# Moving the transposed top probability row block from the Vector engine's quadrant layout to the PE operand layout: direct SBUF-to-SBUF copies with per-head semaphores in place of a DRAM bounce

A Trainium2 kernel in raw Bass, reviewed for correctness before it was run.

## The reference

~~~python
import numpy as np
import jax
import jax.numpy as jnp
def _softmax(x, axis=-1):
    return jax.nn.softmax(x, axis=axis)
def _gelu(x):
    return jax.nn.gelu(x, approximate=True)
def _silu(x):
    return jax.nn.silu(x)
def _sigmoid(x):
    return jax.nn.sigmoid(x)
def _layernorm(x, axis=-1, eps=1e-05):
    m = jnp.mean(x, axis=axis, keepdims=True)
    v = jnp.var(x, axis=axis, keepdims=True)
    return (x - m) / jnp.sqrt(v + eps)
def _scatter_add(tgt, idx, src, axis=0):
    return tgt.at[idx].add(src)
def _segment_sum(src, seg, n):
    return jax.ops.segment_sum(src, seg, n)
kernel_name = 'mk_adaln_d1_jaxref_r8_9622e4'
def setup_inputs(seed: int=0):
    np.random.seed(seed)
    _w = jnp.asarray
    def _L0_attn_setup():
        import jax, jax.numpy as jnp
        import numpy as np
        HEADS, HEAD_SIZE, FREQS, MAX_PERIOD = (16, 64, 32, 1250)
        D_MODEL = 128
        NEG_INF = -1000000000.0
        def sinusoid_embedding(seq_len, frequencies, max_period):
            pos = np.arange(seq_len, dtype=np.float64)[:, None]
            idx = np.arange(frequencies)[None, :]
            inv_freq = max_period ** (-(idx // 2 * 2) / frequencies)
            angle = pos * inv_freq
            table = np.where(idx % 2 == 0, np.sin(angle), np.cos(angle))
            return table.astype(np.float32)
        def relative_causal(scores):
            L = scores.shape[-1]
            d = jnp.clip(jnp.arange(L)[:, None] - jnp.arange(L)[None, :], 0, L - 1)
            return jnp.take_along_axis(scores, d[None, None, :, :], axis=-1)
        key = jax.random.key(seed)
        ks = jax.random.split(key, 4)
        u = np.sqrt(3.0)
        inp = jax.random.normal(ks[0], (2, 256, D_MODEL), dtype=jnp.float32)
        qkv = jax.random.uniform(ks[1], (D_MODEL, 3, HEADS, HEAD_SIZE), jnp.float32, -u, u)
        q_bias = jnp.zeros((HEADS, HEAD_SIZE), jnp.float32)
        positional = jax.random.uniform(ks[2], (FREQS, HEADS, HEAD_SIZE), jnp.float32, -u, u)
        out_kernel = jax.random.uniform(ks[3], (HEADS * HEAD_SIZE, D_MODEL), jnp.float32, -u, u)
        out_bias = jnp.zeros((D_MODEL,), jnp.float32)
        return {'input': inp, 'qkv': qkv, 'q_bias': q_bias, 'positional': positional, 'out_kernel': out_kernel, 'out_bias': out_bias}
    _L0_attn_in = _L0_attn_setup()
    def _L0_ffn_setup():
        import jax, jax.numpy as jnp
        import numpy as np
        B, S, D, H, E = (8, 256, 128, 512, 16)
        key = jax.random.key(seed)
        ks = jax.random.split(key, 4)
        sd = 1.0 / np.sqrt(D).astype(np.float32)
        sh = 1.0 / np.sqrt(H).astype(np.float32)
        return {'x': jax.random.normal(ks[0], (B, S, D), jnp.float32), 'Wg': jax.random.normal(ks[1], (D, E), jnp.float32) * sd, 'bg': jnp.zeros((E,), jnp.float32), 'W1': jax.random.normal(ks[2], (E, D, H), jnp.float32) * sd, 'b1': jnp.zeros((E, H), jnp.float32), 'W2': jax.random.normal(ks[3], (E, H, D), jnp.float32) * sh, 'b2': jnp.zeros((E, D), jnp.float32)}
    _L0_ffn_in = _L0_ffn_setup()
    _L0_c = _w((lambda *s: np.random.randn(*s).astype(np.float32) * 0.05)(8, 128))
    _L0_wmod = _w((lambda *s: np.random.randn(*s).astype(np.float32) * 0.05)(128, 6 * 128) * 128 ** (-0.5))
    _d = {'L0_attn_input': _L0_attn_in['input'], 'L0_attn_qkv': _L0_attn_in['qkv'], 'L0_attn_q_bias': _L0_attn_in['q_bias'], 'L0_attn_positional': _L0_attn_in['positional'], 'L0_attn_out_kernel': _L0_attn_in['out_kernel'], 'L0_attn_out_bias': _L0_attn_in['out_bias'], 'L0_ffn_Wg': _L0_ffn_in['Wg'], 'L0_ffn_bg': _L0_ffn_in['bg'], 'L0_ffn_W1': _L0_ffn_in['W1'], 'L0_ffn_b1': _L0_ffn_in['b1'], 'L0_ffn_W2': _L0_ffn_in['W2'], 'L0_ffn_b2': _L0_ffn_in['b2'], 'L0_c': _L0_c, 'L0_wmod': _L0_wmod}
    _x0 = _d['L0_attn_input']
    _d['L0_attn_input'] = jax.random.normal(jax.random.fold_in(jax.random.key(seed), 1), (8, 512, 128), dtype=_x0.dtype)
    del _x0
    return _d
def reference(L0_attn_input, L0_attn_qkv, L0_attn_q_bias, L0_attn_positional, L0_attn_out_kernel, L0_attn_out_bias, L0_ffn_Wg, L0_ffn_bg, L0_ffn_W1, L0_ffn_b1, L0_ffn_W2, L0_ffn_b2, L0_c, L0_wmod):
    def _L0_attn_ref(input, qkv, q_bias, positional, out_kernel, out_bias):
        import jax, jax.numpy as jnp
        import numpy as np
        HEADS, HEAD_SIZE, FREQS, MAX_PERIOD = (16, 64, 32, 1250)
        D_MODEL = 128
        NEG_INF = -1000000000.0
        def sinusoid_embedding(seq_len, frequencies, max_period):
            pos = np.arange(seq_len, dtype=np.float64)[:, None]
            idx = np.arange(frequencies)[None, :]
            inv_freq = max_period ** (-(idx // 2 * 2) / frequencies)
            angle = pos * inv_freq
            table = np.where(idx % 2 == 0, np.sin(angle), np.cos(angle))
            return table.astype(np.float32)
        def relative_causal(scores):
            L = scores.shape[-1]
            d = jnp.clip(jnp.arange(L)[:, None] - jnp.arange(L)[None, :], 0, L - 1)
            return jnp.take_along_axis(scores, d[None, None, :, :], axis=-1)
        b, s, x = input.shape
        n, h = (HEADS, HEAD_SIZE)
        w = qkv * (3.0 * x * h * n) ** (-0.25)
        q, k, v = jnp.einsum('bsx,xAnh->Abnsh', input, w)
        q = q + q_bias[:, None, :]
        a = jnp.einsum('bnqh,bnkh->bnqk', q, k) * h ** (-0.5)
        sins = jnp.asarray(np.sqrt(2.0) * sinusoid_embedding(s, FREQS, MAX_PERIOD))
        emb = jnp.einsum('sf,fnh->nsh', sins, positional * FREQS ** (-0.5))
        pos_scores = jnp.einsum('bnqh,nvh->bnqv', q, emb) * h ** (-0.5)
        a = a + relative_causal(pos_scores)
        mask = jnp.tril(jnp.ones((s, s), dtype=bool))
        a = jax.nn.softmax(jnp.where(mask, a, NEG_INF), axis=-1)
        o = jnp.einsum('bnqk,bnkh->bqnh', a, v).reshape(b, s, n * h)
        fan_in, fan_out = out_kernel.shape
        out = o @ (out_kernel * (fan_in * fan_out) ** (-0.25)) + out_bias
        return out
    def _L0_ffn_ref(x, Wg, bg, W1, b1, W2, b2):
        import jax, jax.numpy as jnp
        import numpy as np
        B, S, D, H, E = (8, 256, 128, 512, 16)
        d = x.shape[-1]
        xf = x.reshape(-1, d)
        n_tok = xf.shape[0]
        n_exp = Wg.shape[1]
        cap = -(-n_tok // n_exp)
        score = jax.nn.softmax(xf @ Wg + bg, axis=-1)
        gate = jnp.max(score, axis=-1)
        idx = jnp.argmax(score, axis=-1)
        onehot = jax.nn.one_hot(idx, n_exp, dtype=jnp.int32)
        pos = jnp.sum((jnp.cumsum(onehot, axis=0) - 1) * onehot, axis=-1)
        keep = pos < cap
        safe_pos = jnp.where(keep, pos, cap - 1)
        buf = jnp.zeros((n_exp, cap, d), x.dtype).at[idx, safe_pos].add(jnp.where(keep[:, None], xf, 0.0))
        h = jax.nn.relu(jnp.einsum('ecd,edh->ech', buf, W1) + b1[:, None, :])
        y = jnp.einsum('ech,ehd->ecd', h, W2) + b2[:, None, :]
        out = y[idx, safe_pos] * gate[:, None]
        out = jnp.where(keep[:, None], out, 0.0)
        return out.reshape(x.shape)
    x = L0_attn_input
    mod = (_silu(L0_c) @ L0_wmod).reshape(L0_c.shape[0], 6, 1, -1)
    sa, ca, ga, sb, cb, gb = (mod[:, 0], mod[:, 1], mod[:, 2], mod[:, 3], mod[:, 4], mod[:, 5])
    ga = (2 * (ga >= 0) - 1) * jnp.maximum(jnp.abs(ga), 0.25)
    gb = (2 * (gb >= 0) - 1) * jnp.maximum(jnp.abs(gb), 0.25)
    h = _layernorm(x, axis=-1) * (1 + ca) + sa
    x = x + ga * _L0_attn_ref(h, L0_attn_qkv, L0_attn_q_bias, L0_attn_positional, L0_attn_out_kernel, L0_attn_out_bias)
    h = _layernorm(x, axis=-1) * (1 + cb) + sb
    x = x + gb * _L0_ffn_ref(h, L0_ffn_Wg, L0_ffn_bg, L0_ffn_W1, L0_ffn_b1, L0_ffn_W2, L0_ffn_b2)
    return x
_drawn_inputs = setup_inputs
def setup_inputs(seed=0):
    import zlib
    import numpy as np
    out = dict(_drawn_inputs(seed))
    spreads = {'L0_attn_q_bias': (0.0, 0.8),
     'L0_attn_out_bias': (0.0, 0.32),
     'L0_ffn_bg': (0.0, 0.466),
     'L0_ffn_b1': (0.0, 0.8),
     'L0_ffn_b2': (0.0, 0.8)}
    factors = {'L0_attn_positional': 8.0}
    for name, (base, spread) in spreads.items():
        noise = np.random.default_rng([zlib.crc32(name.encode()), seed]).standard_normal(out[name].shape)
        drawn = base * np.exp(spread * noise) if base else spread * noise
        out[name] = jnp.asarray(drawn.astype(out[name].dtype))
    for name, factor in factors.items():
        out[name] = (out[name] * factor).astype(out[name].dtype)
    return out
~~~

## The kernel before

This version passed the check below.

Parts that the change does not touch are left out, as marked.

~~~python
from contextlib import ExitStack
import numpy as np
import concourse.bass as bass
from concourse import mybir
F32 = mybir.dt.float32
F32R = mybir.dt.float32r
BF16 = mybir.dt.bfloat16
U32 = mybir.dt.uint32
ALU = mybir.AluOpType
ACT = mybir.ActivationFunctionType
AX = mybir.AxisListType
P = 128
B, S, D = 8, 512, 128
HEADS, HD, FREQS = 16, 64, 32
PAIRS = HEADS // 2
NJ = B * PAIRS
TILES = B * S // P
QT = S // P
E, FF = 16, 512
CAP = B * S // E
NB = FF // P
ST = CAP // P
EPS = 1e-5
C_QKV = (3.0 * D * HD * HEADS) ** -0.25
C_OUT = (HEADS * HD * D) ** -0.25
NEG = -1e30
BIG = 3e38
WP = 2 * P + P
RW = 3 * D + 1
NOWHERE = 8 * B * S
GW = [S, 384, 384]
NSLOT = 5
EARLY = 3
LAGGING = 5
GROUPS = [[(q, 0) for q in range(4)], [(q, 1) for q in range(1, 4)], [(2, 2), (3, 2), (3, 3)]]
QOFF = [0, 128, 384, 768]
ROFF = [None, 0, 384, 640]
TOP = QT - 1
PAIRED = [[(0, 0), (1, 0), (2, 0)], [(1, 1), (2, 1), (2, 2)]]
LOFF = [0, 384, 640]
QUAD = 32
PW = 1280
V_FIRST = [(0, 0), (0, 3), (0, 1), (0, 2)]
V_OF = [(0, 0, 3)] + [(0, 1, t) for t in range(4)] + [(1, 0, t) for t in range(3)]
WALL = 3 * P + 2 * FREQS
KLO = 1
XHAT_FIRST = [(2, 1), (2, 3), (2, 6), (3, 2)]
TURN = [0, 1, 2, 4]
ORDER = [3, 2, 1, 0]
def program(nc, x_d, xt_d, wall_d, wv_d, cols_d, wo_d, bo_d, wg_d, bg_d, w1_d, w2_d, b2_d, wmod_d,
            consts_d, ktab_d, iota_d, out_d):
    ctx = ExitStack()
    with ctx:
        def sb(name, shape, dt=F32):
            return ctx.enter_context(nc.sbuf_tensor(name, shape, dt))
        def sem(name):
            return ctx.enter_context(nc.semaphore(name))
# ... lines 58 to 116 left out
        qx = sb("qx", [P, 2, S])
        qhi = sb("qhi", [P, 2, S - P], F32R)
        qlo = sb("qlo", [P, 2, S - P], F32R)
        kx = sb("kx", [P, 2, P])
        khi = sb("khi", [P, 2, S], F32R)
        klo = sb("klo", [P, 2, S], F32R)
        v = sb("v", [P, 2, QT, S])
        srow = sb("srow", [P, 4, S])
        nmax = sb("nmax", [P, 2, 8])
        sums = sb("sums", [P, 2, 8])
        rsum = sb("rsum", [P, 2, 8])
        prob = sb("prob", [P, 2, 2, PW])
        pt = sb("pt", [P, 2, 2 * 3 * P])
        quads = [raw[:, 8 * NB * D:8 * NB * D + S], wmod[:, 0:4, :].rearrange("p a d -> p (a d)")]
        top = sb("top", [P, 3, S])
        ohi = sb("ohi", [P, S], F32R)
        olo = sb("olo", [P, S], F32R)
        w1 = raw[:, 0:8 * NB * D].rearrange("p (r n d) -> p r n d", r=8, n=NB)
        w2 = prob[:, :, :, :].rearrange("p a b w -> p (a b w)")[:, 0:8 * NB * D] \
            .rearrange("p (r n d) -> p r n d", r=8, n=NB)
        w1hi, w1lo = (t[:, :, :].rearrange("p a w -> p (a w)")[:, 0:2 * NB * P]
                      .rearrange("p (i n d) -> p i n d", i=2, n=NB) for t in (whi, wlo))
        xhi, xlo = (t[:, :, 0:CAP] for t in (hhi, hlo))
        b2 = v[:, 0, :, :].rearrange("p t s -> p (t s)").rearrange("p (e d) -> p e d", e=E)
        xf = x[:, :, :].rearrange("p t d -> p (t d)")
        slots = xf[:, 0:NSLOT * ST * RW].rearrange("p (a t w) -> p a t w", a=NSLOT, t=ST)
        hid = srow[:, :, :].rearrange("p k s -> p (k s)").rearrange("p (a n c) -> p a n c", a=2, n=NB)
        ye = [row[:, 0:2, 0:D], row[:, 2:4, 0:D], xh[:, 0:2, :], xh[:, 2:4, :]]
        iota = qx[:, :, :].rearrange("p h s -> p (h s)")[:, 0:EARLY * CAP]
        onehot = [v[:, 1, :, 0:CAP], wvhi[:, :].rearrange("p (q c) -> p q c", c=CAP),
                  wvlo[:, :].rearrange("p (q c) -> p q c", c=CAP)]
        h2hi, h2lo = (t[:, :].rearrange("p (t d) -> p t d", d=D) for t in (vhi, vlo))
        yidx = sb("yidx", [P, 4, ST], U32)
        bank = [ctx.enter_context(nc.psum_tensor(f"bank{i}", [P, 512], F32)) for i in range(8)]
        scb, trb, prb, otb, opb = bank[0:2], bank[2:4], bank[4:6], bank[6], bank[7]
        free = [*trb, *prb, *scb]
        xtb = prb[1]
        half_o = [otb, scb[1]]
        V_INTO = [opb, prb[1], trb[0], trb[1]]
        xbuf = nc.dram_tensor("xbuf", [E * CAP, RW], F32).ap()
        moved = nc.dram_tensor("moved", [2, P, S], F32).ap()
        mod_dram = nc.dram_tensor("mod_rows", [B, 3 * D], F32).ap()
        names = ("ident vd consts open small wall0 wall1 wall2 w_v ktab kxt wlq x0 x1 wmod wmodb misc b2 wo zero "
                 "e_silu silu wg_mm bias klt klp flp x0b xr va0 rs0 xn0 t_x0 hn0 vh0 ql0 whp modR xtl xtb bga scr csum wgc fhi flo whi wlo wlo_k mod_mm modT mev mrow modb gates "
                 "rst1 rs1 xn t_x hn vhi vlo hld wv qh ql kl kt wos ol x2t t_a t_s nmr "
                 "sc tt ex rc nm nt tq put got tr evA evB pv oe qp qe kp ke vp ve op "
                 "dch pch va1 va2 x2 rst2 rs2 xh h2a h2 lt le lg lge lm lex oh gate gg pre prx idx scat filled x2st "
                 "xlh iota oneh h2h h2l lim nml tok xl0 xl1 xl2 xl3 xl4 thr w0 w1 w2 w3 w4 w5 w6 w7 w1h w1l tx xt xl hm hr ym y yi ysc0 ysc1 ysc2 ysc3").split()
        s = {n: sem("s_" + n) for n in names}
        class Chain:
            def __init__(self, eng, semaphore):
                self.eng, self.sem, self.n = eng, semaphore, 0
            def __call__(self, ins):
                self.n += 1
                ins.then_inc(self.sem, 1)
                self.eng.wait_ge(self.sem, self.n)
        def wait(eng, name, value):
            if value > 0:
                eng.wait_ge(s[name], value)
        def waits(eng, *pairs):
            for name, value in pairs:
                wait(eng, name, value)
        def batches(turn):
            for b in range(B):
                turn(b, b == 0, b == B - 1)
        def q_cols(a0, a1, h):
            return (slice(None), slice(a0, a1), slice(h * P, h * P + HD))
        def q_raw(a0, a1, h):
            return (slice(None), slice(a0, a1), slice(h * HD, (h + 1) * HD))
        def g_of(tile, a0, a1):
            return tile[:, a0:a1, 0:2 * P].rearrange("p a (h c) -> p a h c", h=2)[:, :, :, HD:P]
        def g_mm(a0, a1):
            i = a0 // 4
            into = (scb[1] if a0 == 0 else trb[0], opb)[i]
            return into[:, (a0 - 4 * i) * P:(a1 - 4 * i) * P].rearrange("p (a h w) -> p a h w", h=2, w=HD)
        def b_mm(a0):
            return (prb[1] if a0 == 0 else otb)[HD:P, 480:496].rearrange("p (h a) -> p h a", h=2)
        def one(tile, b, *rest):
            return tile[(slice(None), bass.ds(b, 1)) + rest]
        lmax, esum, gate, emax, where, late, tmp1, tmp2 = (rsm[:, i, :] for i in range(8))
        def top_of(par, h):
            return top[:, 2 if h else par, :]
        def group_last(h, g):
            return top[:, 1 + h, :] if g == 0 else pt[:, h, ROFF[g]:ROFF[g] + GW[g]]
        def rows_last(h, k, c0, c1):
            return top[:, 1 + h, c0:c1] if k == 0 else pt[:, h, ROFF[k] + c0 - k * P:ROFF[k] + c1 - k * P]
# ... lines 203 to 206 left out
        def _(sp):
# ... lines 208 to 210 left out
            sp.dma_start(wall[:, 0:1, :], wall_d[:, 0:1, :]).then_inc(s["wall0"], 16)
            sp.dma_start(h2T[HD:P, :], ktab_d).then_inc(s["ktab"], 16)
            sp.dma_start(consts[:, 512:], consts_d[:, 128:]).then_inc(s["consts"], 16)
            for h in range(2):
                sp.dma_start(kx[HD:P, h, :], ktab_d[:, 0:P]).then_inc(s["kxt"], 16)
            sp.dma_start(wmod[:, 2:6, :], wmod_d.rearrange("p (a b) -> p a b", a=6)[:, 2:6, :]).then_inc(s["wmodb"], 16)
            sp.dma_start(wall[:, 1:4, :], wall_d[:, 1:4, :]).then_inc(s["wall1"], 16)
            sp.dma_start(wv, wv_d).then_inc(s["w_v"], 16)
            sp.dma_start(wall[:, 4:PAIRS, :], wall_d[:, 4:PAIRS, :]).then_inc(s["wall2"], 16)
            sp.dma_start(bo[:, :], bo_d.rearrange("(p a) -> p a", a=1)).then_inc(s["misc"], 16)
            sp.dma_start(wg[:, :], wg_d).then_inc(s["misc"], 16)
            sp.dma_start(bg[:, :], bg_d.rearrange("(a n) -> a n", a=1).to_broadcast([P, E])).then_inc(s["misc"], 16)
            sp.dma_start(x[:, QT:2 * QT, :], x_d[:, QT:2 * QT, :]).then_inc(s["x1"], 16)
            sp.dma_start(wo[:, :, :], wo_d).then_inc(s["wo"], 16)
            sp.dma_start(x[:, 2 * QT:TILES, :], x_d[:, 2 * QT:TILES, :]).then_inc(s["xr"], 16)
            out_v = out_d.rearrange("b (t p) d -> p b t d", p=P)
            def load_w1(e, slot):
                sp.dma_start(w1[:, slot, :, :], w1_d[e].rearrange("p (n d) -> p n d", n=NB))\
                    .then_inc(s[f"w{slot}"], 16)
            def load_w2(e, slot):
                sp.dma_start(w2[:, slot, :, :], w2_d[e])\
                    .then_inc(s[f"w{slot}"], 16)
            def rows(e):
                sp.dma_start(slots[:, e % NSLOT, :, :], xbuf.rearrange("(e t p) w -> e p t w", p=P, t=ST)[e])\
                    .then_inc(s[f"xl{e % NSLOT}"], 16)
            def rows_of(e):
                return xbuf.rearrange("(e t p) w -> e p t w", p=P, t=ST)[e]
            def early_rows(e):
                sp.dma_start(slots[:, e, :, 0:D], rows_of(e)[:, :, 0:D]).then_inc(s["xlh"], 16)
            def other_columns(e):
                sp.dma_start(slots[:, e, :, D:RW], rows_of(e)[:, :, D:RW]).then_inc(s[f"xl{e}"], 16)
            def xt_of(n):
                sp.dma_start(h2T[:, :], xt_d[:, n * S:(n + 1) * S]).then_inc(s["xtl"], 16)
            def store(b):
                p = b - 1
                sp.wait_ge(s["x2"], b)
                sp.dma_start(out_v[:, bass.ds(p, 1), :, :].rearrange("p a t d -> p (a t) d"),
                             row[:, :, D:2 * D]).then_inc(s["x2st"], 16)
            def move_quads(j, par, h):
                sp.wait_ge(s["tq"], 2 * j + h + 1)
                wait(sp, "got", 32 * j)
                sp.dma_start(moved[h], quads[h]).then_inc(s["put"], 16)
                sp.wait_ge(s["put"], 16 * (2 * j + h + 1))
                wait(sp, "pv", j - 1 + h)
                sp.dma_start(top_of(par, h).rearrange("p (i w) -> p i w", i=4),
                             moved[h].rearrange("(i k) (c w) -> (k c) i w", i=4, c=4)).then_inc(s["got"], 16)
            def open_rows(r0, r1):
                for r in range(r0, r1):
                    sp.dma_start(xbuf.rearrange("(p r) w -> p r w", p=P)[:, r:r + 1, :],
                                 fill[:, None, :]).then_inc(s["filled"], 16)
            def mod_rows():
                sp.wait_ge(s["gates"], 2)
                sp.dma_start(mod_dram, mrow[:, :, :].rearrange("p a d -> p (a d)")).then_inc(s["mrow"], 16)
            def mod_spread(n):
                sp.wait_ge(s["mrow"], 16)
                sp.dma_start(modb[:, n, :, :].rearrange("p a d -> p (a d)"),
                             mod_dram[n:n + 1, :].to_broadcast([P, 3 * D])).then_inc(s["modb"], 16)
            def weights_free():
                sp.wait_ge(s["flo"], 1)
                sp.wait_ge(s["flp"], 2)
                sp.wait_ge(s["wlo_k"], 2)
                sp.wait_ge(s["wlo"], 2)
                sp.wait_ge(s["wlq"], 4)
                sp.wait_ge(s["wv"], 3)
                sp.wait_ge(s["wg_mm"], 6)
                sp.wait_ge(s["vp"], 5)
            def between(b, a):
                if b == 0 and a in (2, 3, 4):
                    open_rows(4 * (a - 2), 4 * (a - 1))
                if (b, a) == (0, 5):
                    mod_rows()
                if (b, a) == (0, 6):
                    for n in range(4):
                        mod_spread(n)
                if (b, a) == (0, 7):
                    for n in range(4, B):
                        mod_spread(n)
                if b == 1 and a < 5:
                    open_rows(12 + 4 * a, 16 + 4 * a)
                if b > 0 and a == 1:
                    store(b)
                if b > 0 and a == 3:
                    sp.wait_ge(s["lt"], b)
                    xt_of(b)
                if (b, a) == (2, 0):
                    weights_free()
# ... lines 297 to 310 left out
            for e in range(EARLY):
                early_rows(e)
            sp.wait_ge(s["pv"], NJ)
            sp.dma_start(iota, iota_d.to_broadcast([P, EARLY * CAP])).then_inc(s["iota"], 16)
            for e in range(8):
# ... lines 316 to 334 left out
        def _(gp):
# ... lines 336 to 419 left out
            def scatter(b, tiles):
                waits(gp, ("filled", 16 * 32), ("gg", b), ("h2", b), ("thr", b), ("idx", b), ("x2st", 16 * b))
                for t in tiles:
                    gp.indirect_dma_start(out=xbuf, out_offset=bass.IndirectOffsetOnAxis(ap=sidx[:, t:t + 1], axis=0),
                                          in_=row[:, t, :], in_offset=None,
                                          bounds_check=last_row, oob_is_err=False).then_inc(s["scat"], 16)
# ... lines 426 to 428 left out
            def divide(j, par, h, *others):
                waits(gp, ("pch", 1), ("rc", 2 * j + h + 1), *others)
                for q in (TOP, 2, 1, 0):
                    part = prob[:, par, h, QOFF[q]:QOFF[q] + P * (q + 1)]
                    end = gp.tensor_scalar(part, part, rsum[:, par, 4 * h + q:4 * h + q + 1], 1.0,
                                           ALU.mult, ALU.mult)
                    if q == TOP:
                        end.then_inc(s["nt"], 1)
                end.then_inc(s["nm"], 1)
            def turn(b, first, last):
                for a in range(PAIRS):
# ... lines 440 to 502 left out
            def expert(e, r):
                gp.wait_ge(s["yi"], e + 1)
                for t in range(ST):
                    gp.wait_ge(s["y"], ST * e + t + 1)
                    gp.indirect_dma_start(out=out_d.rearrange("b s d -> (b s) d"),
                                          out_offset=bass.IndirectOffsetOnAxis(ap=yidx[:, r, t:t + 1], axis=0),
                                          in_=ye[r][:, t, :], in_offset=None,
                                          bounds_check=last_token, oob_is_err=False).then_inc(s[f"ysc{r}"], 16)
# ... lines 511 to 517 left out
        def _(act):
# ... lines 519 to 550 left out
            def normed(n):
                act.wait_ge(s["t_x"], n + 1)
                wait(act, "vlo", n)
                act.activation(hn[:, :], xtb[:, :], ACT.Identity, bias=modT[:, 0, bass.ds(n, 1)],
                               scale=modT[:, 1, bass.ds(n, 1)]).then_inc(s["hn"], 1)
            def high(n):
                act.wait_ge(s["hn"], n + 1)
                wait(act, "vp", 8 * n)
                wait(act, "hld", 2 * n)
                act.activation(vhi[:, :], hn[:, :], ACT.Copy).then_inc(s["vhi"], 1)
            def evac_k(j, h, source=prb[0]):
                act.wait_ge(s["kp"], j + 1)
                act.activation(khi[0:HD, h, :], source[h * HD:(h + 1) * HD, :], ACT.Copy, scale=C_QKV)
                act.activation(kx[0:HD, h, :], source[h * HD:(h + 1) * HD, 0:P], ACT.Copy, scale=C_QKV)\
                    .then_inc(s["ke"], 1)
            def high_q(j, h):
                act.wait_ge(s["qe"], 2 * j + h + 1)
                act.activation(qhi[:, h, :], qx[:, h, P:S], ACT.Copy).then_inc(s["qh"], 1)
            def evac_v(n, source, g, t, tiles=1):
                act.wait_ge(s["vp"], n)
                act.activation(v[:, g, t, :], source[:, :], ACT.Copy).then_inc(s["ve"], tiles)
            def high_wv():
                act.wait_ge(s["w_v"], 16)
# ... lines 574 to 588 left out
            def exps(j, par, k):
                h, q = k // QT, ORDER[k % QT]
                act.wait_ge(s["tt"], 8 * j + k + 1)
                act.activation(prob[:, par, h, QOFF[q]:QOFF[q] + P * (q + 1)], srow[:, k % 4, 0:P * (q + 1)],
                               ACT.Exp, bias=nmax[:, par, k:k + 1], scale=-1.0,
                               accum_out=sums[:, par, 4 * h + q:4 * h + q + 1]).then_inc(s["ex"], 1)
            def evac_pt(j, i):
                act.wait_ge(s["tr"], 4 * j + i + 1)
                h, g = divmod(i, 2)
                act.activation(pt[:, h, LOFF[g]:LOFF[g] + 3 * P], trb[i % 2][:, 0:3 * P], ACT.Copy)\
                    .then_inc(s["evB"], 1)
            def evac_last(i, source):
                act.wait_ge(s["tr"], 4 * (NJ - 1) + i + 1)
                h, g = divmod(i, 3)
                act.activation(group_last(h, g), source[:, 0:GW[g]], ACT.Copy)\
                    .then_inc(s["evB"], 1)
            def evac_o(j):
                act.wait_ge(s["pv"], j + 1)
                act.activation(ohi[:, :], otb[:, :], ACT.Copy, scale=C_QKV * C_OUT).then_inc(s["oe"], 1)
            def token_rows(b):
                act.wait_ge(s["t_a"], b)
                wait(act, "scat", 64 * (b - 1))
                act.activation(row[:, :, D:2 * D], xtb[:, :].rearrange("p (t d) -> p t d", t=QT), ACT.Copy)\
                    .then_inc(s["x2"], 1)
# ... lines 613 to 693 left out
            for i in range(2):
                half = slice(i * S // 2, (i + 1) * S // 2)
                high_w1(i, 16)
                act.wait_ge(s["pv"], NJ + i)
                act.activation(ohi[:, half], half_o[i][:, half], ACT.Copy, scale=C_QKV * C_OUT).then_inc(s["oe"], 1)
            token_rows(B)
            xhat_last()
# ... lines 701 to 721 left out
        def _(pe):
# ... lines 723 to 769 left out
            def first_products():
# ... lines 771 to 786 left out
                pe.wait_ge(s["vlo"], 1)
                k_of(whi, vlo[:, :], 2).then_inc(s["kp"], 1)
                q_of(0, whi, vlo[:, :], 2).then_inc(s["qp"], 1)
                q_of(1, whi, vlo[:, :], 2).then_inc(s["qp"], 1)
            first_products()
            pe.wait_ge(s["wmodb"], 16)
# ... lines 793 to 796 left out
            def project(out, a, cols, n, name):
# ... lines 798 to 803 left out
                last.then_inc(s[name], 1)
            def project_q(j, n, a, h, ve=0):
                if h == 0:
                    if j > 1:
# ... lines 808 to 810 left out
                else:
                    wait(pe, "ve", ve)
                project(prb[h][:, :], a, slice(h * P, (h + 1) * P), n, "qp")
            def project_k(j, n, a):
                pe.wait_ge(s["qe"], 2 * j + 1)
                project(prb[0][:, :], a, slice(2 * P, 3 * P), n, "kp")
            def project_v(out, g, t):
                cols, rows = slice(g * S, (g + 1) * S), slice(t * P, (t + 1) * P)
                for i, (h, w) in enumerate(((vhi, wvhi), (vhi, wvlo), (vlo, wvhi))):
                    last = pe.matmul(out[:, :], h[:, rows], w[:, cols], start=(i == 0), stop=(i == 2))
                last.then_inc(s["vp"], 1)
            def scores(j, k):
                h, q = k // QT, ORDER[k % QT]
# ... lines 824 to 827 left out
                if j == 0 and k == 4:
                    pe.wait_ge(s["klp"], 1)
                if k % QT == 0:
                    if k == 0 or j in (0, NJ - 1):
                        pe.wait_ge(s["kl"], 2 * j + h + 1)
                wait(pe, "tt", 8 * j + k - 1)
                out = scb[k % 2][:, 0:P * (q + 1)]
                if q == 0:
                    last = pe.matmul(out, qx[:, h, 0:P], kx[:, h, :], start=True, stop=True)
                else:
                    for i, (a, b) in enumerate(((qhi, khi), (qhi, klo), (qlo, khi))):
                        last = pe.matmul(out, a[:, h, (q - 1) * P:q * P], b[:, h, 0:P * (q + 1)],
                                         start=(i == 0), stop=(i == 2))
                last.then_inc(s["sc"], 1)
            def transpose_group(out, j, par, h, g, groups=PAIRED):
                if g == 0:
                    if (j, h) == (NJ - 1, 1):
                        pe.wait_ge(s["nml"], 1)
                    else:
                        pe.wait_ge(s["nm"], 2 * j + h + 1)
                if j == 0 and g < 2:
                    pe.wait_ge(s[("vd", "ve")[g]], 2 + 2 * g)
                for n, (q, k) in enumerate(groups[g]):
                    last = pe.transpose(out[:, n * P:(n + 1) * P],
                                        prob[:, par, h, QOFF[q] + k * P:QOFF[q] + (k + 1) * P], ident)
                last.then_inc(s["tr"], 1)
            def transposes(j, par, h, g):
                i = 2 * h + g
                if i >= 2:
                    pe.wait_ge(s["evB"], 4 * j + i - 1)
                transpose_group(trb[i % 2], j, par, h, g)
            def weighted(j, a, par, ve):
                pe.wait_ge(s["evB"], 4 * (j + 1))
                pe.wait_ge(s["ve"], ve)
                wait(pe, "ol", j)
                g, at = a // 4, a % 4 * P
                for k in range(TOP):
                    for h in range(2):
                        pe.matmul(otb[h * HD:(h + 1) * HD, k * P:TOP * P], v[:, g, k, at + h * HD:at + (h + 1) * HD],
                                  pt[:, h, LOFF[k]:LOFF[k] + (TOP - k) * P], start=(k == 0), stop=False)
                pe.wait_ge(s["got"], 32 * (j + 1))
                for k in range(QT):
                    for h in range(2):
                        last = pe.matmul(otb[h * HD:(h + 1) * HD, TOP * P:S].rearrange("p (i w) -> p i w", w=QUAD),
                                         v[:, g, k, at + h * HD:at + (h + 1) * HD],
                                         top_of(par, h).rearrange("p (i n w) -> p n i w", i=4, n=QT)[:, k, :, :],
                                         start=False, stop=(k == TOP))
                last.then_inc(s["pv"], 1)
            def project_out(j, a):
                pe.wait_ge(s["ol"], j + 1)
                for i, (w, o) in enumerate(((wohi, ohi), (wohi, olo), (wolo, ohi))):
                    last = pe.matmul(opb[:, :], w[:, a, :], o[:, :], start=(a == 0 and i == 0),
                                     stop=(a == PAIRS - 1 and i == 2))
                last.then_inc(s["op"], 1)
            def turn_a(b):
                pe.wait_ge(s["x2t"], b)
                for q in range(QT):
                    last = pe.transpose(xtb[:, q * P:(q + 1) * P], h2T[:, q * P:(q + 1) * P], ident)
                last.then_inc(s["t_a"], 1)
            def turn_a_halves():
                for i in range(2):
                    pe.wait_ge(s["x2t"], B + i)
                    for q in (2 * i, 2 * i + 1):
                        last = pe.transpose(trb[i][:, q * P:(q + 1) * P], h2T[:, q * P:(q + 1) * P], ident)
                    last.then_inc(s["t_s"], 1)
            def column_sums():
                pe.wait_ge(s["scr"], 4)
                pe.matmul(xtb[:, 0:2 * B * E], ones32, scaled, start=True, stop=True).then_inc(s["csum"], 1)
            def logits_t(b):
                pe.wait_ge(s["x2t"], b)
                pe.wait_ge(s["wgc"], 2)
                for q in range(QT):
                    last = pe.matmul(xtb[2 * E * q:2 * E * (q + 1), 0:P], wgc[:, b - 1, :], h2T[:, q * P:(q + 1) * P],
                                     start=True, stop=True)
                last.then_inc(s["lt"], 1)
            def turn_l(b):
                pe.wait_ge(s["le"], b)
                pe.transpose(xtb[:, 0:P], lT, ident).then_inc(s["lg"], 1)
            def logits_last():
                for q in range(QT):
                    last = pe.matmul(otb[:, q * E:(q + 1) * E], h2T[:, q * P:(q + 1) * P], wgc[:, B - 1, 0:E],
# ... lines 909 to 923 left out
            def first_step(k):
# ... lines 925 to 931 left out
                if k == 5:
                    pe.wait_ge(s["qe"], 2)
                if k == 7:
                    pe.wait_ge(s["modR"], 1)
# ... lines 936 to 945 left out
            def step(j, par, b, a, first, last):
# ... lines 947 to 950 left out
                for k in range(8):
# ... lines 952 to 968 left out
                    if before and k == 1 and not (last and V_OF[a][0]):
                        pe.wait_ge(s["qe"], 2 * j + 2)
                        if a == 5:
                            pe.wait_ge(s["vlo"], b + 2)
# ... lines 973 to 984 left out
                    if (a, k) == (3 if first else 2, 4) and not last:
                        pe.wait_ge(s["ve"], j + 4)
                        turn_x(b + 1)
                    if (a, k) in ((1, 5), (3, 7), (4, 4), (5, 4)) and not first:
                        pe.wait_ge(s["ve"], 8 * B if last and a >= 5 else j + 4)
                        (turn_a, None, logits_t, turn_l, places)[a - 1](b)
                    if (a, k) == (5, 4) and first:
                        pe.wait_ge(s["ve"], j + 4)
                        column_sums()
                    if k == 5 and after:
# ... lines 995 to 1020 left out
            project_out(NJ - 2, PAIRS - 2)
            pe.wait_ge(s["evA"], 3)
            pe.wait_ge(s["evB"], 4 * (NJ - 1) + 3)
            pe.wait_ge(s["ve"], NJ)
            pe.wait_ge(s["ol"], NJ - 1)
            for i in range(2):
                for k in range(2 * i + 2):
                    c0_, c1_ = max(k * P, i * S // 2), (i + 1) * S // 2
                    for h in range(2):
                        at = (PAIRS - 1) % 4 * P + h * HD
                        last = pe.matmul(half_o[i][h * HD:(h + 1) * HD, c0_:c1_],
                                         v[:, (PAIRS - 1) // 4, k, at:at + HD],
                                         rows_last(h, k, c0_, c1_),
                                         start=(k == 0), stop=(k == 2 * i + 1))
                last.then_inc(s["pv"], 1)
            for i in range(2):
                half = slice(i * S // 2, (i + 1) * S // 2)
# ... lines 1038 to 1098 left out
            def down(e, r):
                wait(pe, "y", ST * (e - 1))
                for t in range(ST):
                    if (e, t) == (E - 1, ST - 1):
# ... lines 1103 to 1127 left out
        def _(dve):
# ... lines 1129 to 1172 left out
                                            ALU.subtract, ALU.mult)
                end.then_inc(s[done], 1)
            first_stats(2, "x0b", "va0")
            first_stats(0, "x0", "va1")
            dve.wait_ge(s["e_silu"], 2)
            link(dve.reciprocal(silu[:, 2, :], silu[:, 1, :]))
            dve.tensor_tensor(silu[:, 3, :], silu[:, 2, :], smallT[:, 8:16], ALU.mult).then_inc(s["silu"], 1)
            def low_g(a0, a1, source, after, name):
                dve.wait_ge(s[source], after)
                dve.tensor_tensor(g_of(wlo, a0, a1), g_mm(a0, a1), g_of(whi, a0, a1), ALU.subtract)\
                    .then_inc(s[name], 1)
            first_xhat(2, "rs0", "xn0")
            first_xhat(0, "rs1", "xn")
            low_g(0, 1, "fhi", 3, "flo")
            dve.wait_ge(s["vh0"], 1)
            dve.tensor_scalar(hn[:, 2 * P:S], opb[:, 2 * P:S], modT[:, 1, 0:1], modT[:, 0, 0:1], ALU.mult, ALU.add)\
                .then_inc(s["hn0"], 1)
            dve.wait_ge(s["hn0"], 1)
            dve.tensor_tensor(vlo[:, 2 * P:S], hn[:, 2 * P:S], vhi[:, 2 * P:S], ALU.subtract)
            dve.wait_ge(s["vhi"], 1)
            dve.tensor_scalar(hn[:, 0:2 * P], prb[0][:, 0:2 * P], modT[:, 1, 0:1], modT[:, 0, 0:1], ALU.mult, ALU.add)\
                .then_inc(s["hn"], 1)
            dve.wait_ge(s["hn"], 1)
            dve.tensor_tensor(vlo[:, 0:2 * P], hn[:, 0:2 * P], vhi[:, 0:2 * P], ALU.subtract).then_inc(s["vlo"], 1)
            dve.wait_ge(s["kt"], 1)
            dve.tensor_tensor(klo[HD:P, 0, :], h2T[HD:P, :], khi[HD:P, 0, :], ALU.subtract).then_inc(s["klt"], 1)
            def late_columns():
                dve.wait_ge(s["mod_mm"], 2)
                dve.tensor_copy(modT[:, 2, :], trb[1][:, 0:B])
                dve.tensor_scalar(modT[:, 3, :], trb[1][:, B:2 * B], 1.0, None, ALU.add)
                dve.tensor_copy(modT[:, 4, :], trb[1][:, 2 * B:3 * B]).then_inc(s["modR"], 1)
            def scores(j, par, k):
                q = ORDER[k % QT]
                w = P * (q + 1)
                waits(dve, ("consts", 16), ("sc", 8 * j + k + 1), ("ex", 8 * j + k - 3))
                dve.tensor_tensor_reduce(out=srow[:, k % 4, 0:w], in0=scb[k % 2][:, 0:w], in1=mask[:, S - w:S],
                                         scale=-1.0, scalar=BIG, op0=ALU.add, op1=ALU.min,
                                         accum_out=nmax[:, par, k:k + 1]).then_inc(s["tt"], 1)
            def transpose_top(j, par, h):
                dve.wait_ge(s["nt"], 2 * j + h + 1)
                wait(dve, "put", 16 * (2 * j + h - 1))
                dve.transpose(quads[h].rearrange("p (c n w) -> p n c w", c=4, n=QT),
                              prob[:, par, h, QOFF[TOP]:PW].rearrange("p (n k c) -> p n c k", n=QT, c=4))\
                    .then_inc(s["tq"], 1)
            def evac_last(i, source):
                dve.wait_ge(s["tr"], 4 * (NJ - 1) + i + 1)
                h, g = divmod(i, 3)
                dve.tensor_copy(group_last(h, g), source[:, 0:GW[g]]).then_inc(s["evA"], 1)
            def recip(j, par, h):
                dve.wait_ge(s["ex"], 8 * j + 4 * h + 4)
                dve.reciprocal(rsum[:, par, 4 * h:4 * h + 4], sums[:, par, 4 * h:4 * h + 4]).then_inc(s["rc"], 1)
            def evac_q(j, a, h):
                dve.wait_ge(s["qp"], 2 * j + h + 1)
                dve.scalar_tensor_tensor(qx[:, h, :], prb[h][:, :], qbias[:, h, a:a + 1], qtab,
                                         ALU.add, ALU.mult).then_inc(s["qe"], 1)
            def low_k(j, h):
                source = opb if j == 0 else prb[0]
                dve.wait_ge(s["ke"], 2 * j + h + 1)
                dve.scalar_tensor_tensor(klo[0:HD, h, :], source[h * HD:(h + 1) * HD, :], C_QKV, khi[0:HD, h, :],
                                         ALU.mult, ALU.subtract).then_inc(s["kl"], 1)
            def low_o(j):
                dve.wait_ge(s["oe"], j + 1)
                dve.scalar_tensor_tensor(olo[:, :], otb[:, :], C_QKV * C_OUT, ohi[:, :], ALU.mult, ALU.subtract)\
                    .then_inc(s["ol"], 1)
            def low_o_half(i):
                half = slice(i * S // 2, (i + 1) * S // 2)
                dve.wait_ge(s["oe"], NJ + i)
                dve.scalar_tensor_tensor(olo[:, half], half_o[i][:, half], C_QKV * C_OUT, ohi[:, half],
                                         ALU.mult, ALU.subtract).then_inc(s["ol"], 1)
            def residual_half(i):
                half = slice(i * S // 2, (i + 1) * S // 2)
                dve.wait_ge(s["xtb"], B)
                dve.wait_ge(s["op"], NJ)
                dve.scalar_tensor_tensor(h2T[:, half], opb[:, half], modT[:, 4, B - 1:B], h2T[:, half],
                                         ALU.mult, ALU.add).then_inc(s["x2t"], 1)
            def residual(b):
                dve.wait_ge(s["gates"], 2)
                dve.wait_ge(s["xtb"], b)
                dve.wait_ge(s["op"], 8 * b)
                dve.scalar_tensor_tensor(h2T[:, :], opb[:, :], modT[:, 4, b - 1:b], h2T[:, :], ALU.mult, ALU.add)\
                    .then_inc(s["x2t"], 1)
# ... lines 1254 to 1277 left out
            def logits_out(b):
                dve.wait_ge(s["lt"], b)
                wait(dve, "lex", b - 1)
                dve.tensor_copy(lT, xtb[:, 0:P]).then_inc(s["le"], 1)
            def gating(b, source=xtb[:, 0:P], w=2 * E):
# ... lines 1283 to 1310 left out
            def token_numbers(b):
                wait(dve, "scat", 64 * (b - 1))
                dve.tensor_copy(row[:, :, 3 * D:RW], token[:, bass.ds((b - 1) * QT, QT)][:, :, None])\
                    .then_inc(s["thr"], 1)
# ... lines 1315 to 1475 left out
            def first_v(n, i):
                dve.wait_ge(s["vp"], n)
                g, t = V_FIRST[i]
                dve.tensor_copy(v[:, g, t, :], V_INTO[i][:, :]).then_inc(s["vd"], 1)
# ... lines 1480 to 1500 left out
            def divide_last():
                dve.wait_ge(s["rc"], 2 * NJ)
                for q in range(QT):
                    part = prob[:, 1, 1, QOFF[q]:QOFF[q] + P * (q + 1)]
# ... lines 1505 to 1527 left out
            def output(e, t0=0, t1=ST):
                r, width = e % 4, (t1 - t0) * P
                if t0 == 0:
                    wait(dve, f"ysc{r}", 32 * (e // 4))
                    if e == 0:
                        dve.wait_ge(s["scat"], 64 * B)
# ... lines 1534 to 1543 left out
            def bias_ahead():
                there = slots[:, (E - 1) % NSLOT, :, :]
                wait(dve, f"ysc{(E - 1) % 4}", 32 * ((E - 1) // 4))
                dve.tensor_copy(yidx[:, (E - 1) % 4, :], there[:, :, 3 * D]).then_inc(s["yi"], 1)
                link(dve.tensor_tensor(there[:, :, 0:D], there[:, :, 2 * D:3 * D],
# ... lines 1549 to 1617 left out
def kernel(**inputs):
# ... lines 1619 to 1624 left out
    for name, a in laid + [("consts", consts), ("ktab", ktab), ("iota", iota)]:
        a = np.ascontiguousarray(a)
        arrays[f"in_{name}"] = a
        args.append(nc.dram_tensor(f"in_{name}", a.shape, mybir.dt.from_np(a.dtype), kind="ExternalInput").ap())
    out = nc.dram_tensor("out_0", (B, S, D), F32, kind="ExternalOutput").ap()
# ... lines 1630 to 1633 left out
~~~

## The change

The Vector engine transposes the top row block of the probabilities in 32×32 blocks into `quads[h]`, and a DMA then spreads those blocks over 128 partitions in `top`. The change drops the trip through the DRAM buffer `moved`. It issues four copies per head straight from SBUF to SBUF, one per 32-partition quadrant. The semaphores `put` and `got` become one semaphore per head, `got0` and `got1`; each tells the PE that the rows have arrived and tells the Vector engine that `quads[h]` may be overwritten.

~~~diff
--- before.py
+++ after.py
@@ -153,14 +153,13 @@
         xtb = prb[1]
         half_o = [otb, scb[1]]
         V_INTO = [opb, prb[1], trb[0], trb[1]]
         xbuf = nc.dram_tensor("xbuf", [E * CAP, RW], F32).ap()
-        moved = nc.dram_tensor("moved", [2, P, S], F32).ap()
         mod_dram = nc.dram_tensor("mod_rows", [B, 3 * D], F32).ap()
         names = ("ident vd consts open small wall0 wall1 wall2 w_v ktab kxt wlq x0 x1 wmod wmodb misc b2 wo zero "
                  "e_silu silu wg_mm bias klt klp flp x0b xr va0 rs0 xn0 t_x0 hn0 vh0 ql0 whp modR xtl xtb bga scr csum wgc fhi flo whi wlo wlo_k mod_mm modT mev mrow modb gates "
                  "rst1 rs1 xn t_x hn vhi vlo hld wv qh ql kl kt wos ol x2t t_a t_s nmr "
-                 "sc tt ex rc nm nt tq put got tr evA evB pv oe qp qe kp ke vp ve op "
+                 "sc tt ex rc nm nt tq got0 got1 tr evA evB pv oe qp qe kp ke vp ve op "
                  "dch pch va1 va2 x2 rst2 rs2 xh h2a h2 lt le lg lge lm lex oh gate gg pre prx idx scat filled x2st "
                  "xlh iota oneh h2h h2l lim nml tok xl0 xl1 xl2 xl3 xl4 thr w0 w1 w2 w3 w4 w5 w6 w7 w1h w1l tx xt xl hm hr ym y yi ysc0 ysc1 ysc2 ysc3").split()
         s = {n: sem("s_" + n) for n in names}
         class Chain:
@@ -247,14 +246,12 @@
                 sp.dma_start(out_v[:, bass.ds(p, 1), :, :].rearrange("p a t d -> p (a t) d"),
                              row[:, :, D:2 * D]).then_inc(s["x2st"], 16)
             def move_quads(j, par, h):
                 sp.wait_ge(s["tq"], 2 * j + h + 1)
-                wait(sp, "got", 32 * j)
-                sp.dma_start(moved[h], quads[h]).then_inc(s["put"], 16)
-                sp.wait_ge(s["put"], 16 * (2 * j + h + 1))
                 wait(sp, "pv", j - 1 + h)
-                sp.dma_start(top_of(par, h).rearrange("p (i w) -> p i w", i=4),
-                             moved[h].rearrange("(i k) (c w) -> (k c) i w", i=4, c=4)).then_inc(s["got"], 16)
+                for i in range(4):
+                    sp.dma_start(top_of(par, h)[:, i * P:(i + 1) * P], quads[h][i * QUAD:(i + 1) * QUAD, :])\
+                        .then_inc(s[f"got{h}"], 16)
             def open_rows(r0, r1):
                 for r in range(r0, r1):
                     sp.dma_start(xbuf.rearrange("(p r) w -> p r w", p=P)[:, r:r + 1, :],
                                  fill[:, None, :]).then_inc(s["filled"], 16)
@@ -864,9 +861,10 @@
                 for k in range(TOP):
                     for h in range(2):
                         pe.matmul(otb[h * HD:(h + 1) * HD, k * P:TOP * P], v[:, g, k, at + h * HD:at + (h + 1) * HD],
                                   pt[:, h, LOFF[k]:LOFF[k] + (TOP - k) * P], start=(k == 0), stop=False)
-                pe.wait_ge(s["got"], 32 * (j + 1))
+                pe.wait_ge(s["got0"], 64 * (j + 1))
+                pe.wait_ge(s["got1"], 64 * (j + 1))
                 for k in range(QT):
                     for h in range(2):
                         last = pe.matmul(otb[h * HD:(h + 1) * HD, TOP * P:S].rearrange("p (i w) -> p i w", w=QUAD),
                                          v[:, g, k, at + h * HD:at + (h + 1) * HD],
@@ -1209,9 +1207,9 @@
                                          scale=-1.0, scalar=BIG, op0=ALU.add, op1=ALU.min,
                                          accum_out=nmax[:, par, k:k + 1]).then_inc(s["tt"], 1)
             def transpose_top(j, par, h):
                 dve.wait_ge(s["nt"], 2 * j + h + 1)
-                wait(dve, "put", 16 * (2 * j + h - 1))
+                wait(dve, f"got{h}", 64 * j)
                 dve.transpose(quads[h].rearrange("p (c n w) -> p n c w", c=4, n=QT),
                               prob[:, par, h, QOFF[TOP]:PW].rearrange("p (n k c) -> p n c k", n=QT, c=4))\
                     .then_inc(s["tq"], 1)
             def evac_last(i, source):
~~~

## The check

The check is the build for the chip, then a run in the instruction-level simulator with its race detector on. The run must end, and the outputs must be finite and agree with the reference within bounds. The ways it can end:

A. it passes
B. a data race: two accesses to the same memory (SBUF, PSUM or DRAM) that nothing orders, a PSUM bank conflict among them
C. a semaphore race: a wait that different increments can meet, or an increment or clear that is not ordered with a wait and can change what the wait sees
D. deadlock or hang: instructions wait on each other for ever, whether the build finds the cycle, the simulator stops, or the run times out
E. NaN or inf turns up in an output or on the way
F. wrong values: finite, but they differ from the reference by more than the check allows
G. a read of memory that was never written or still holds another tile's data, or an access out of bounds
H. the build refuses the kernel: no space, an operand or instruction that the hardware rules do not allow, or a check of the builder such as low-precision accumulation
I. the chip stops the program with an error

## The review, before the run

**Element mapping.** The old second DMA gave `top[4k+c, i*128+w] = moved[i*32+k, c*128+w]`, from `"(i k) (c w) -> (k c) i w"`. The new copy for quadrant i reads `quads[h][i*QUAD:(i+1)*QUAD, :]`, shape [32, 512], and writes `top_of(par, h)[:, i*P:(i+1)*P]`, shape [128, 128]. Both hold 16384 elements.
- In source order, element (k, 128c+w) has flat index 512k+128c+w. In the destination that index is partition 4k+c, column w, so the mapping is identical.
- Each side keeps its partitions in dim 0. No later dim steps a partition, which is the form the Trainium skill's DMA page warns about. Looping over i in Python is what avoids it.

**Shape mismatch.** This place deserves the least trust. Elsewhere the visible plain copies appear to use equal shapes on both sides, for example `fill[:, None, :]`. Here the two sides agree only in element count.
- The DMA page describes the engine count as taken from each side's own slowest dim (32 and 128 give 16 engines), and mentions copies whose two sides are split differently. So the hardware form exists.
- If the builder insists on equal shapes, the build stops here. If it re-splits the destination into [32, 4, 128], a partition step would land in a later dim. No line shown settles this.

**Counts.** Each `move_quads(j, par, h)` adds 4×16 = 64 to `got{h}`.
- The PE waits for `64 * (j + 1)` on both semaphores, meaning all four copies of trips 0..j.
- The Vector engine waits for `64 * j` before trip j, meaning all copies through j-1.
- Trip 0 skips its wait because `wait` ignores 0.

**Can another trip's increments fill a wait?** Copies of trip j+1 on head h need `tq >= 2(j+1)+h+1`. That comes from a transpose issued after `got{h} >= 64*(j+1)`. So all of trip j has landed before trip j+1 can add anything. A single shared `got` would have mixed the two heads' partial counts once SP stopped waiting on it; the split closes that.

**`quads[h]` reuse.** The DMA reads it and the next transpose overwrites it. `wait(dve, f"got{h}", 64 * j)` orders the two on DMA completion. The write before the read is covered by `sp.wait_ge(s["tq"], 2 * j + h + 1)`.

**`top` reuse.** Head 0 alternates between slots 0 and 1, and `pv >= j-1` means the product of trip j-2 has finished. Head 1 always uses slot 2, and `pv >= j` means trip j-1 has finished. The wait stands before all four copies. For the last trip, `evac_last` fills `top` from the PE as before.

**Deadlock.** The Vector engine's wait is now stronger. `transpose_top(j, par, 1)` needs `got1` of trip j-1, and SP issues those copies only after `pv >= j-1`, so after `weighted(j-2)`.
- - That product needs `low_o(j-3)`, `evB` and the copies of j-2, all from earlier work.
- The visible tail (`project_out(NJ-2, ...)` and the final half products after the loop) suggests a product lag of one step. `weighted(j-2)` then runs in step j-1, before the Vector engine reaches trip j's transposes.
- Head 0 needs only the product before that, `weighted(j-3)`, since its copies of trip j-1 wait for `pv >= j-2`. No cycle appears, though the step bodies are not all shown.

**SP no longer stops for `put`.** Nothing visible on SP relied on that wait. `w1` ends at `8*NB*D`, where `quads[0]` begins. The last reads of `quads` complete before the `weighted` products that raise `pv`.

**Leftover names.** `put`, `got` and `moved` have no visible use left. The semaphore count is unchanged (two removed, two added).

**Uninitialised reads and numerics.** The four copies cover all 512 columns and 128 partitions of the slot. Data stays F32 with no cast, so HWDGE is allowed and values are bit-identical.

Chances: A 0.67, B 0.06, C 0.03, D 0.04, E 0.01, F 0.04, G 0.02, H 0.12, I 0.01.

Forecast: A

## The result

The version passed the check. It also gave the right result on a Trainium2 chip.

## An earlier try

An earlier version of this change failed with a semaphore race:

~~~text
SemaphoreRace: DVE (I-11990) waits for semaphore $181 s_got >= 64, which can be met by SP (I-75) (incremented it to 16), SP (I-76) (incremented it to 32), SP (I-77) (incremented it to 48), SP (I-78) (incremented it to 64) and also by SP (I-80) (incremented it to 80), SP (I-81) (incremented it to 96), SP (I-82) (incremented it to 112), SP (I-83) (incremented it to 128): on hardware the wait may pass after either.
~~~

From that version to this one:

~~~diff
--- before.py
+++ after.py
@@ -152,19 +152,19 @@
         free = [*trb, *prb, *scb]
         xtb = prb[1]
         half_o = [otb, scb[1]]
         V_INTO = [opb, prb[1], trb[0], trb[1]]
         xbuf = nc.dram_tensor("xbuf", [E * CAP, RW], F32).ap()
         mod_dram = nc.dram_tensor("mod_rows", [B, 3 * D], F32).ap()
         names = ("ident vd consts open small wall0 wall1 wall2 w_v ktab kxt wlq x0 x1 wmod wmodb misc b2 wo zero "
                  "e_silu silu wg_mm bias klt klp flp x0b xr va0 rs0 xn0 t_x0 hn0 vh0 ql0 whp modR xtl xtb bga scr csum wgc fhi flo whi wlo wlo_k mod_mm modT mev mrow modb gates "
                  "rst1 rs1 xn t_x hn vhi vlo hld wv qh ql kl kt wos ol x2t t_a t_s nmr "
-                 "sc tt ex rc nm nt tq got tr evA evB pv oe qp qe kp ke vp ve op "
+                 "sc tt ex rc nm nt tq got0 got1 tr evA evB pv oe qp qe kp ke vp ve op "
                  "dch pch va1 va2 x2 rst2 rs2 xh h2a h2 lt le lg lge lm lex oh gate gg pre prx idx scat filled x2st "
                  "xlh iota oneh h2h h2l lim nml tok xl0 xl1 xl2 xl3 xl4 thr w0 w1 w2 w3 w4 w5 w6 w7 w1h w1l tx xt xl hm hr ym y yi ysc0 ysc1 ysc2 ysc3").split()
         s = {n: sem("s_" + n) for n in names}
         class Chain:
             def __init__(self, eng, semaphore):
                 self.eng, self.sem, self.n = eng, semaphore, 0
             def __call__(self, ins):
                 self.n += 1
                 ins.then_inc(self.sem, 1)
@@ -244,19 +244,19 @@
                 p = b - 1
                 sp.wait_ge(s["x2"], b)
                 sp.dma_start(out_v[:, bass.ds(p, 1), :, :].rearrange("p a t d -> p (a t) d"),
                              row[:, :, D:2 * D]).then_inc(s["x2st"], 16)
             def move_quads(j, par, h):
                 sp.wait_ge(s["tq"], 2 * j + h + 1)
                 wait(sp, "pv", j - 1 + h)
                 for i in range(4):
                     sp.dma_start(top_of(par, h)[:, i * P:(i + 1) * P], quads[h][i * QUAD:(i + 1) * QUAD, :])\
-                        .then_inc(s["got"], 16)
+                        .then_inc(s[f"got{h}"], 16)
             def open_rows(r0, r1):
                 for r in range(r0, r1):
                     sp.dma_start(xbuf.rearrange("(p r) w -> p r w", p=P)[:, r:r + 1, :],
                                  fill[:, None, :]).then_inc(s["filled"], 16)
             def mod_rows():
                 sp.wait_ge(s["gates"], 2)
                 sp.dma_start(mod_dram, mrow[:, :, :].rearrange("p a d -> p (a d)")).then_inc(s["mrow"], 16)
             def mod_spread(n):
                 sp.wait_ge(s["mrow"], 16)
@@ -856,19 +856,20 @@
             def weighted(j, a, par, ve):
                 pe.wait_ge(s["evB"], 4 * (j + 1))
                 pe.wait_ge(s["ve"], ve)
                 wait(pe, "ol", j)
                 g, at = a // 4, a % 4 * P
                 for k in range(TOP):
                     for h in range(2):
                         pe.matmul(otb[h * HD:(h + 1) * HD, k * P:TOP * P], v[:, g, k, at + h * HD:at + (h + 1) * HD],
                                   pt[:, h, LOFF[k]:LOFF[k] + (TOP - k) * P], start=(k == 0), stop=False)
-                pe.wait_ge(s["got"], 128 * (j + 1))
+                pe.wait_ge(s["got0"], 64 * (j + 1))
+                pe.wait_ge(s["got1"], 64 * (j + 1))
                 for k in range(QT):
                     for h in range(2):
                         last = pe.matmul(otb[h * HD:(h + 1) * HD, TOP * P:S].rearrange("p (i w) -> p i w", w=QUAD),
                                          v[:, g, k, at + h * HD:at + (h + 1) * HD],
                                          top_of(par, h).rearrange("p (i n w) -> p n i w", i=4, n=QT)[:, k, :, :],
                                          start=False, stop=(k == TOP))
                 last.then_inc(s["pv"], 1)
             def project_out(j, a):
                 pe.wait_ge(s["ol"], j + 1)
@@ -1201,19 +1202,19 @@
             def scores(j, par, k):
                 q = ORDER[k % QT]
                 w = P * (q + 1)
                 waits(dve, ("consts", 16), ("sc", 8 * j + k + 1), ("ex", 8 * j + k - 3))
                 dve.tensor_tensor_reduce(out=srow[:, k % 4, 0:w], in0=scb[k % 2][:, 0:w], in1=mask[:, S - w:S],
                                          scale=-1.0, scalar=BIG, op0=ALU.add, op1=ALU.min,
                                          accum_out=nmax[:, par, k:k + 1]).then_inc(s["tt"], 1)
             def transpose_top(j, par, h):
                 dve.wait_ge(s["nt"], 2 * j + h + 1)
-                wait(dve, "got", 64 * (2 * j + h - 1))
+                wait(dve, f"got{h}", 64 * j)
                 dve.transpose(quads[h].rearrange("p (c n w) -> p n c w", c=4, n=QT),
                               prob[:, par, h, QOFF[TOP]:PW].rearrange("p (n k c) -> p n c k", n=QT, c=4))\
                     .then_inc(s["tq"], 1)
             def evac_last(i, source):
                 dve.wait_ge(s["tr"], 4 * (NJ - 1) + i + 1)
                 h, g = divmod(i, 3)
                 dve.tensor_copy(group_last(h, g), source[:, 0:GW[g]]).then_inc(s["evA"], 1)
             def recip(j, par, h):
                 dve.wait_ge(s["ex"], 8 * j + 4 * h + 4)
~~~

## Why

The change rests on three things: what a count on `got0` or `got1` means, when `quads[h]` and `top` may be overwritten, and whether a reshaping copy keeps the layout.

**Counts.** The earlier try decides this. It used one `got` for both heads, and the Vector engine waited for `64 * (2 * j + h - 1)`. The value 64 arises only where `2 * j + h` is 2, so j = 1 and h = 0. That wait meant "the four copies of trip 0, head 0 have landed".

SP issued head 1's four copies without waiting for head 0's. The tool therefore named the copies counted to 64 and those counted to 128 as able to meet the same wait. An early completion from head 1 could fill in for a missing one from head 0, and the transpose would then overwrite `quads[0]` while a copy still read it. The Trainium skill's page "DMA: Bandwidth & Descriptors" describes this for two DMAs in flight on one semaphore.

In the version before, `sp.wait_ge(s["put"], 16 * (2 * j + h + 1))` kept one `put` copy in flight at a time. The old `got` could mix its heads inside a trip, but every waiter asked for a multiple of 32, a whole trip.

Now `.then_inc(s[f"got{h}"], 16)` gives each head 64 per trip, and every wait is a multiple of 64. The four copies still share a semaphore in flight, but no wait asks for a value between. Trip j+1 cannot add early: its copies wait for `tq` from a transpose that itself passed `wait(dve, f"got{h}", 64 * j)` with the next j.

The PE waits for both heads. A wait left at `32 * (j + 1)` would pass in trip 0 with half the increments; this was not run.

**`quads[h]`.** The `tq` wait orders the transpose before the copies, and the `got{h}` wait orders the copies before the next transpose. The old SP wait on `got` protected `moved`, which no longer exists.

**`top`.** `wait(sp, "pv", j - 1 + h)` stands before all four copies. Head 0 alternates two slots, so the product of trip j-2 must be done. Head 1 has one slot, so that of trip j-1 must be done. Dropping `+ h` would take away the wait shown here that directly orders head 1's copies after the product that read its slot; whether the step order left out above would still order them is not shown, and this was not run.

**Layout.** The transpose puts query 32i+w, key 128n+4k+c at `quads[h]` partition 32i+k, column 128c+32n+w. Copy i walks its source as 512k+128c+w', with w' = 32n+w. Its destination walks 128p+w', so p is 4k+c. The PE reads `"p (i n w) -> p n i w"`, which is key 4k+c of block n. The builder accepted the [32, 512] source with the [128, 128] destination, and the values agreed with the reference.

**No cycle.** The Vector engine now waits for copies that themselves wait for `pv`, a longer chain than the old wait on `put`. The completed run shows that it does not close; the step order that makes this so is in lines left out above.

The runs do not show how much time the direct copies save, nor whether a wider set of orders would be safe.

## On a chip

A simulator pass leaves open how the DMA engines split a copy whose two sides have different leading dims (32 and 128, so 16 engines by the engine-count rule on the Trainium skill's page "DMA: Bandwidth & Descriptors") and how completions of copies in flight interleave. Here the Trainium2 run gave the right result, so with whatever split the chip used the data landed where it should for this shape. The second rests on the code's waits, since a right result on a chip covers no timings beyond those that the chip met.

## The review in hindsight

The forecast was right. The deciding step was the section on whether another trip's increments can fill a wait: it followed trip j+1's copies back through `tq` to the `got{h}` wait, and it said that a shared `got` would mix the heads' partial counts. The earlier try failed in just that way.

One phrase there is loose. It says the mixing arises once SP "stopped waiting on it", meaning `got`. The old SP wait on `got` was `32 * j` for both heads and did not separate the two heads of one trip. The wait that kept the Vector engine's release clean was on `put`, after each first copy, and it was removed together with that semaphore.

The place it trusted least, the unequal shapes of the two sides, turned out to build and to give right values. Leaving it as an open chance was fair, since no line shown settled it. The element mapping was worked out correctly by comparing flat order with the old second DMA.

## What to carry to other kernels

When a change removes a wait between DMAs, list every wait on their semaphores and ask whether each value is the full count of every DMA that can be issued on that semaphore before the value is reached. If a waiter needs only one group's copies while another group's can also be counting, give each group its own semaphore, or let the wait ask for the full count of both groups. Then check that the next use of the same semaphore cannot begin until a waiter has seen the previous full count. For a copy that reshapes between partitions, write out the flat element order on both sides and keep partitions in dim 0 of each.
